# A change to a kernel

A Trainium2 kernel in Tile for eight cores. Each change is traced through the code before it is run; then its result is given, and at the end why.

## The inputs

From the reference program:

~~~python
kernel_name = 'mk_seq_preln_d1_jaxref_r8_a76617'
~~~

The reference program's inputs, by name, type and shape, before any split over the cores:

~~~text
L0_attn_x: bfloat16 [8, 512, 128]
L0_attn_Wq: bfloat16 [128, 128]
L0_attn_bq: bfloat16 [128]
L0_attn_Wk: bfloat16 [128, 128]
L0_attn_bk: bfloat16 [128]
L0_attn_Wv: bfloat16 [128, 128]
L0_attn_bv: bfloat16 [128]
L0_attn_Wo: bfloat16 [128, 128]
L0_attn_bo: bfloat16 [128]
L0_attn_head_mask: bfloat16 [16]
L0_ffn_Wfc_s: bfloat16 [128, 512]
L0_ffn_bfc_s: bfloat16 [512]
L0_ffn_Wproj_s: bfloat16 [512, 128]
L0_ffn_bproj_s: bfloat16 [128]
L0_ffn_Wr: bfloat16 [128, 8]
L0_ffn_Wfc: bfloat16 [8, 128, 512]
L0_ffn_bfc: bfloat16 [8, 512]
L0_ffn_Wproj: bfloat16 [8, 512, 128]
L0_ffn_bproj: bfloat16 [8, 128]
~~~

## The kernel

This version passes the check below.

~~~python
import concourse.bass as bass
import concourse.tile as tile
from concourse import mybir
import numpy as np
import ml_dtypes
from concourse.masks import make_identity
_N_CORES = 8
F32 = mybir.dt.float32
BF16 = mybir.dt.bfloat16
I32 = mybir.dt.int32
U32 = mybir.dt.uint32
ALU = mybir.AluOpType
ACT = mybir.ActivationFunctionType
PSUM = bass.MemoryType.PSUM
H, D, C = 16, 8, 128
T = 512
NT = 4
E = 8
NE = E + 1
HID = 512
EPS = 1e-5
SCALE = 1.0 / (8.0 ** 0.5)
SHIFT = 72.0 / SCALE
Z_LO, Z_HI, Z_FLOOR = 4e-31, 3e36, 1e-34
K_LO = -80.0 / SCALE
(O_INDK, O_INDQ, O_PERM, O_GM, O_BC, O_SEL, O_HS, O_EIO, O_RM) = (
    0, 512, 1024, 1152, 1156, 1164, 1168, 1184, 1192)
N_CONST = 1196
def _constants():
    p = np.arange(128)
    a = np.zeros((128, N_CONST), np.float32)
    h, d = p // 8, p % 8
    g, j = h // 4, h % 4
    r = p % 32
    a[p, O_INDK + 128 * g + 32 * j + 8] = -0.5
    a[p, O_INDQ + 128 * g + 32 * j + 9] = -0.5
    a[p, O_PERM + 32 * j + d] = 1.0
    for k in range(4):
        a[g == k, O_GM + k] = 1.0
        a[p == 32 * k + 8, O_SEL + k] = -1.0
    a[r == 9, O_BC : O_BC + 4] = 1.0
    a[r == 8, O_BC + 4 : O_BC + 8] = 1.0
    a[r == 9, O_BC + 4 : O_BC + 8] = SHIFT
    a[p, O_HS + h] = 1.0
    a[r < 8, O_RM] = 1.0
    a[:, O_EIO : O_EIO + 8] = np.arange(8)
    return a.astype(ml_dtypes.bfloat16)
def input_shard_spec():
    return {"L0_attn_x": (("core_a", "core_b", "hbm"), None, None)}
def kernel(tc, ins, outs):
    nc = tc.nc
    out = outs[0][:, :, :]
    ins = {k: v[tuple(slice(None) for _ in v.shape)] for k, v in ins.items()}
    x = ins["L0_attn_x"]
    Wfc, Wproj = ins["L0_ffn_Wfc"], ins["L0_ffn_Wproj"]
    consts_t = nc.inline_tensor(_constants(), name="consts_t")
    consts = consts_t[:, :]
    with (
        tc.tile_pool(name="const", bufs=1) as cst,
        tc.tile_pool(name="work", bufs=1) as wk,
        tc.tile_pool(name="ptile", bufs=7) as pp,
        tc.tile_pool(name="htile", bufs=6) as hp,
        tc.tile_pool(name="small", bufs=2) as sm,
        tc.tile_pool(name="ps", bufs=1, space=PSUM) as psP,
    ):
        last = [None]
        def mm(*args, **kw):
            last[0] = nc.tensor.matmul(*args, **kw)
        def transpose(*args):
            last[0] = nc.tensor.transpose(*args)
        def behind(fn, *args):
            with tc.issue_after(last[0].ins):
                fn(*args)
        count = [0]
        def ps(shape, dt, bank):
            count[0] += 1
            return psP.tile(shape, dt, name=f"ps{count[0]}", offset=2048 * bank)
        zero = cst.tile([128, T], BF16, name="zero")
        nc.vector.memset(zero[:], 0.0)
        mhalf = cst.tile([128, NT], F32, name="mhalf")
        nc.vector.memset(mhalf[:], -0.5)
        kz = cst.tile([128, H, T], BF16, name="kz")
        nc.vector.memset(kz[:, 0:4, :], 0.0)
        identt = cst.tile([128, 128], BF16, name="ident")
        make_identity(nc, identt[:])
        ident = identt[:]
        x_sb = cst.tile([128, NT, C], BF16, name="x_sb")
        nc.sync.dma_start(out=x_sb[:], in_=x[0].rearrange("(p n) c -> p n c", n=NT))
        wnat = cst.tile([128, 4, C], BF16, name="wnat")
        nc.scalar.dma_start(out=wnat[:, 1, :], in_=ins["L0_attn_Wk"][:, :])
        nc.sync.dma_start(out=wnat[:, 0, :], in_=ins["L0_attn_Wq"][:, :])
        cb = cst.tile([128, N_CONST], BF16, name="cb")
        bqk = cst.tile([128, 2], BF16, name="bqk")
        nc.scalar.dma_start(out=bqk[:, 0:1], in_=ins["L0_attn_bk"].rearrange("(p o) -> p o", o=1))
        nc.sync.dma_start(out=bqk[:, 1:2], in_=ins["L0_attn_bq"].rearrange("(p o) -> p o", o=1))
        nc.scalar.dma_start(out=cb[:], in_=consts)
        nc.sync.dma_start(out=wnat[:, 2, :], in_=ins["L0_attn_Wv"][:, :])
        bv_b = cst.tile([128, C], BF16, name="bv_b")
        nc.sync.dma_start(out=bv_b[:], in_=ins["L0_attn_bv"].partition_broadcast(128))
        nc.sync.dma_start(out=wnat[:, 3, :], in_=ins["L0_attn_Wo"][:, :])
        bo_b = cst.tile([128, C], BF16, name="bo_b")
        nc.sync.dma_start(out=bo_b[:], in_=ins["L0_attn_bo"].partition_broadcast(128))
        hm = cst.tile([128, H], BF16, name="hm")
        nc.sync.dma_start(out=hm[:], in_=ins["L0_attn_head_mask"].partition_broadcast(128))
        wfc = cst.tile([128, NE, HID], BF16, name="wfc")
        w0b = cst.tile([128, NE, HID], BF16, name="w0b")
        wpj = cst.tile([128, NE, 4, C], BF16, name="wpj")
        wr = cst.tile([128, E], BF16, name="wr")
        wr0 = cst.tile([128, E], BF16, name="wr0")
        bpj = cst.tile([128, C], BF16, name="bpj")
        nc.gpsimd.memset(bpj[:], 0.0)
        nc.sync.dma_start(out=wr[:], in_=ins["L0_ffn_Wr"][:, :])
        nc.sync.dma_start(out=wr0[:], in_=ins["L0_ffn_Wr"][0, :].partition_broadcast(128))
        nc.sync.dma_start(out=bpj[0:E, :], in_=ins["L0_ffn_bproj"][:, :])
        nc.sync.dma_start(out=bpj[E:NE, :], in_=ins["L0_ffn_bproj_s"].rearrange("(o c) -> o c", o=1))
        nc.sync.dma_start(out=wfc[:, 0, :], in_=ins["L0_ffn_Wfc_s"][:, :])
        nc.sync.dma_start(out=wfc[:, 1:NE, :], in_=Wfc.rearrange("e c h -> c e h"))
        nc.sync.dma_start(out=w0b[:, 0, :], in_=ins["L0_ffn_Wfc_s"][0, :].partition_broadcast(128))
        nc.sync.dma_start(out=w0b[:, 1:NE, :], in_=Wfc[:, 0, :].partition_broadcast(128))
        nc.sync.dma_start(
            out=wpj[:, 0, :, :], in_=ins["L0_ffn_Wproj_s"].rearrange("(p j) c -> p j c", j=4)
        )
        nc.sync.dma_start(
            out=wpj[:, 1:NE, :, :], in_=Wproj.rearrange("e (p j) c -> p e j c", j=4)
        )
        wpad = cst.tile([128, 2, H, 32], BF16, name="wpad")
        nc.gpsimd.memset(wpad[:, 1], 0.0)
        nc.gpsimd.memset(wpad[:, 0], 0.0)
        ones = cst.tile([128, 128], BF16, name="ones")
        nc.gpsimd.memset(ones[:], 1.0)
        warm = ps([128, T], F32, 3)
        for i in range(6):
            nc.tensor.matmul(warm[:], lhsT=zero[:, 0:128], rhs=zero[:], start=True, stop=True)
        xh = wk.tile([128, NT, C], BF16, name="xh")
        xT = wk.tile([128, T], BF16, name="xT")
        wT = cst.tile([128, 4, C], BF16, name="wT")
        bqkf = cst.tile([128, 2], F32, name="bqkf")
        bmask = cst.tile([128, 2, 4], BF16, name="bmask")
        bias0 = wk.tile([128, 2, 4], F32, name="bias0")
        def ln_stats(src, n, tagn):
            st = sm.tile([128, n, 6], F32, name="st" + tagn)
            mv = sm.tile([128, n, 2], F32, name="mv" + tagn)
            for i in range(n):
                nc.vector.bn_stats(st[:, i, :], src[:, i, :])
            for i in range(n):
                nc.vector.bn_aggr(mv[:, i, :], st[:, i, :])
            rstd = sm.tile([128, n], F32, name="rstd" + tagn)
            nc.gpsimd.tensor_scalar(rstd[:], mv[:, :, 1], EPS, None, ALU.add)
            pw_inst = nc.gpsimd.tensor_tensor(rstd[:], rstd[:], mhalf[:, 0:n], ALU.pow)
            return mv, rstd, pw_inst
        def ln_apply(dst, src, n, stats):
            mv, rstd, _ = stats
            for i in range(n):
                nc.vector.tensor_scalar(
                    dst[:, i, :], src[:, i, :], mv[:, i, 0:1], rstd[:, i : i + 1], ALU.subtract, ALU.mult
                )
        def wtrans(idx, bank):
            pw = ps([128, len(idx), C], BF16, bank)
            for k, i in enumerate(idx):
                nc.tensor.transpose(pw[:, k, :], wnat[:, i, :], ident)
            return pw
        def xtrans(hf):
            px = ps([128, 2, C], BF16, 4 + hf)
            for k in range(2):
                nc.tensor.transpose(px[:, k, :], xh[:, 2 * hf + k, :], ident)
            nc.vector.tensor_copy(xT[:, 256 * hf : 256 * hf + 256], px[:].rearrange("p n c -> p (n c)"))
        lna = ln_stats(x_sb[:, 0:2, :], 2, "a")
        with tc.issue_after(lna[2].ins):
            lnb = ln_stats(x_sb[:, 2:4, :], 2, "b")
        pow_b = lnb[2]
        ln_apply(xh[:, 0:2, :], x_sb[:, 0:2, :], 2, lna)
        pw = wtrans((1, 0), 7)
        warm2 = ps([128, T], F32, 3)
        for i in range(10):
            nc.tensor.matmul(warm2[:, 0:256], lhsT=zero[:, 0:128], rhs=zero[:, 0:256], start=True, stop=True)
        nc.scalar.activation(wT[:, 0:2, :], pw[:], ACT.Copy)
        with tc.issue_after(pow_b.ins):
            nc.gpsimd.tensor_copy(bqkf[:], bqk[:])
        nc.scalar.activation(wpad[:, 0:2, :, 0:8], wT[:, 0:2, :].rearrange("c w (h d) -> c w h d", d=D), ACT.Copy)
        xtrans(0)
        ln_apply(xh[:, 2:4, :], x_sb[:, 2:4, :], 2, lnb)
        for i in range(2):
            bm_inst = nc.gpsimd.tensor_scalar(
                bmask[:, i, :], cb[:, O_GM : O_GM + 4], bqkf[:, i : i + 1], None, ALU.mult
            )
        def biases():
            pb0 = ps([128, 8], F32, 6)
            nc.tensor.matmul(
                pb0[:], lhsT=cb[:, O_PERM : O_PERM + 128], rhs=bmask[:].rearrange("p a b -> p (a b)"),
                start=True, stop=True,
            )
            nc.vector.tensor_tensor(
                bias0[:].rearrange("p a b -> p (a b)"), pb0[:], cb[:, O_BC : O_BC + 8], ALU.add
            )
        qT = wk.tile([128, 4, T], BF16, name="qT")
        kT = wk.tile([128, 4, T], BF16, name="kT")
        sq = [wk.tile([128, 2, 256], BF16, name=f"sq{hf}") for hf in range(2)]
        def padded(dst, w, g, cols, first):
            lw = wpad[:, w, 4 * g : 4 * g + 4, :].rearrange("c h d -> c (h d)")
            mm(dst, lhsT=lw, rhs=xT[:, cols], start=first, stop=False, skip_group_check=True)
        def aug(dst, w, g, hf, last):
            o_ = (O_INDK, O_INDQ)[w] + 128 * g
            nc.tensor.matmul(dst, lhsT=cb[:, o_ : o_ + 128], rhs=sq[hf][:, w, :], start=False, stop=last,
                             skip_group_check=True)
        def evac(w, g, cols, src, eng):
            dst = (kT, qT)[w][:, g, cols]
            b = bias0[:, w, g : g + 1]
            if eng is nc.scalar:
                return nc.scalar.activation(dst, src, ACT.Identity, bias=b, scale=1.0)
            return eng.tensor_scalar(dst, src, b, None, ALU.add)
        with tc.issue_after(bm_inst.ins):
            for g in range(1, 4):
                kz_inst = nc.gpsimd.memset(kz[:, 4 * g : 4 * g + 4, :], 0.0)
        def first_half(hf):
            cols = slice(256 * hf, 256 * hf + 256)
            pk = []
            for w in range(2):
                qk = ps([128, 256], F32, 4 * hf + w)
                nc.tensor.matmul(qk[:], lhsT=wT[:, w, :], rhs=xT[:, cols], start=True, stop=True)
                nc.scalar.activation(
                    sq[hf][:, w, :], qk[:], ACT.Square, bias=bqkf[:, w : w + 1], scale=1.0
                )
            for w in range(2):
                pk.append(ps([128, 256], F32, (2, 6)[hf] + w))
                padded(pk[w][:], w, 0, cols, True)
            if hf == 0:
                with tc.issue_after(last[0].ins):
                    biases()
            for w in range(2):
                aug(pk[w][:], w, 0, hf, True)
                ev = evac(w, 0, cols, pk[w][:], nc.scalar if (hf == 0 and w == 1) else nc.vector)
                if w == 0:
                    spread(0, cols, [nc.vector] * 4)
            return ev
        spread_inst = [None]
        def spread(g, cols, engs):
            for j in range(4):
                rows = slice(32 * j, 32 * j + 32)
                spread_inst[0] = engs[j].tensor_copy(kz[rows, 4 * g + j, cols], kT[rows, g, cols])
        xtrans(1)
        ev0 = first_half(0)
        with tc.issue_after(ev0.ins):
            first_half(1)
        full = slice(0, T)
        def qkgroup(g):
            for w in range(2):
                pk = ps([128, T], F32, 6 + w)
                padded(pk[:], w, g, full, True)
                for hf in range(2):
                    aug(pk[:, 256 * hf : 256 * hf + 256], w, g, hf, hf == 1)
                evac(w, g, full, pk[:], nc.vector)
            spread(g, full, [nc.vector] * 4)
        v_aug = cst.tile([128, NT, H, 10], BF16, name="v_aug")
        v_sb = wk.tile([128, NT, C], BF16, name="v_sb")
        kmin = wk.tile([128, 4], F32, name="kmin")
        kms = wk.tile([128, 4, 4], BF16, name="kms")
        wkey = wk.tile([128, 4, NT, 4], F32, name="wkey")
        sel = cb[:, O_SEL : O_SEL + 4]
        def values():
            pw2 = wtrans((2, 3), 6)
            nc.vector.tensor_copy(wT[:, 2:4, :], pw2[:])
            pv = ps([128, NT, C], F32, 7)
            for n in range(NT):
                nc.tensor.matmul(
                    pv[:, n, :], lhsT=xT[:, n * 128 : (n + 1) * 128], rhs=wT[:, 2, :], start=True, stop=True
                )
            nc.vector.tensor_tensor(
                v_sb[:], pv[:], bv_b[:].unsqueeze(1).to_broadcast([128, NT, C]), ALU.add
            )
        def weights(gs):
            n = len(gs)
            pkw = ps([128, n, NT, 4], F32, 7)
            for i, g in enumerate(gs):
                nc.vector.tensor_reduce(kmin[:, g : g + 1], kT[:, g, :], mybir.AxisListType.X, ALU.min)
                nc.vector.tensor_scalar(kms[:, g, :], sel, kmin[:, g : g + 1], -1.0, ALU.mult, ALU.mult)
                nc.tensor.matmul(
                    pkw[:, i], lhsT=ones[:], rhs=kms[:, g, :].unsqueeze(1).to_broadcast([128, NT, 4]),
                    start=(i == 0), stop=False, skip_group_check=True,
                )
                for kt in range(NT):
                    nc.tensor.matmul(
                        pkw[:, i, kt, :], lhsT=kT[:, g, kt * 128 : (kt + 1) * 128], rhs=sel,
                        start=False, stop=(i == n - 1 and kt == NT - 1), skip_group_check=True,
                    )
            g0 = gs[0]
            nc.scalar.activation(wkey[:, g0 : g0 + n], pkw[:], ACT.Exp, scale=SCALE)
            for g in gs:
                nc.vector.tensor_tensor(
                    v_aug[:, :, 4 * g : 4 * g + 4, 0:8],
                    v_sb[:, :, 32 * g : 32 * g + 32].rearrange("p n (h d) -> p n h d", d=D),
                    wkey[:, g].unsqueeze(3).to_broadcast([128, NT, 4, D]),
                    ALU.mult,
                )
                nc.vector.tensor_copy(v_aug[:, :, 4 * g : 4 * g + 4, 8], wkey[:, g])
        def fold():
            with tc.issue_after(kz_inst.ins):
                nc.gpsimd.tensor_tensor(wr[:], wr[:], wr0[:], ALU.subtract)
                for e in range(NE):
                    nc.gpsimd.tensor_tensor(wfc[:, e, :], wfc[:, e, :], w0b[:, e, :], ALU.subtract)
            nc.sync.dma_start(out=wfc[0:1, 0, :], in_=ins["L0_ffn_bfc_s"].rearrange("(o h) -> o h", o=1))
            nc.sync.dma_start(
                out=wfc[0:1, 1:NE, :], in_=ins["L0_ffn_bfc"].rearrange("(o e) h -> o e h", o=1)
            )
        pieces = [(0, (0, 1)), (1, (0,)), (1, (1,))]
        mine = [wk.tile([128, len(q), C], BF16, name=f"mine{i}") for i, (_, q) in enumerate(pieces)]
        every = [wk.tile([128, 8, len(q) * C], BF16, name=f"every{i}") for i, (_, q) in enumerate(pieces)]
        state = [dict() for _ in range(2)]
        slot = [0]
        def sexp(hf, m, jp, kp, tag="p"):
            q0 = hf * 256
            s = ps([128, 4, 256], F32, 2 * (slot[0] % 3))
            slot[0] += 1
            for k2 in range(2):
                for b in range(2):
                    j = 2 * jp + b
                    kt = 2 * kp + k2
                    nc.tensor.matmul(
                        s[:, 2 * b + k2, :],
                        lhsT=kz[:, 4 * m + j, kt * 128 : (kt + 1) * 128],
                        rhs=qT[:, m, q0 : q0 + 256],
                        start=True,
                        stop=True,
                    )
            if tag == "p":
                p = pp.tile([128, 4, 256], BF16, name="p", tag="p")
            else:
                p = wk.tile([128, 4, 256], BF16, name=tag)
            nc.scalar.activation(p[:], s[:], ACT.Exp, scale=SCALE)
            return p
        def pvmul(hf, m, jp, kp, p):
            if "o" not in state[hf]:
                state[hf]["o"] = ps([128, 2, H, 9], F32, 6)
            o = state[hf]["o"]
            for b in range(2):
                h = 4 * m + 2 * jp + b
                for k2 in range(2):
                    for qt in range(2):
                        nc.tensor.matmul(
                            o[:, qt, h, :],
                            lhsT=p[:, 2 * b + k2, qt * 128 : (qt + 1) * 128],
                            rhs=v_aug[:, 2 * kp + k2, h, 0:9],
                            start=m == 0 and jp == 0 and kp == 0 and b == 0 and k2 == 0 and qt == 0,
                            stop=m == 3 and jp == 1 and kp == 1 and b == 1 and k2 == 1 and qt == 1,
                            skip_group_check=True,
                        )
        def attention(hf, m0, m1):
            for m in range(m0, m1):
                for jp in range(2):
                    for kp in range(2):
                        pvmul(hf, m, jp, kp, sexp(hf, m, jp, kp))
        gbf = [cst.tile([128, 2, C], BF16, name=f"gbf{hf}") for hf in range(2)]
        with tc.issue_after(kz_inst.ins):
            for hf in range(2):
                nc.gpsimd.memset(gbf[hf][:], 0.0)
                nc.gpsimd.memset(gbf[hf][:, :, E : E + 1], 1.0)
        sfx = [""]
        okc = wk.tile([128, 3], F32, name="okc")
        kok = wk.tile([128, 4], F32, name="kok")
        one4 = cst.tile([128, 4], F32, name="one4")
        nc.gpsimd.memset(one4[:], 1.0)
        flag = wk.tile([128, 16], BF16, name="flag")
        flags = wk.tile([128, 8, 16], BF16, name="flags")
        def check_rows():
            nc.vector.scalar_tensor_tensor(
                kok[:], kmin[:], K_LO, one4[:], ALU.is_ge, ALU.mult, accum_out=okc[:, 2:3]
            )
            okn = sm.tile([128, 1], F32, name="okn")
            nc.vector.tensor_reduce(okn[:], okc[:], mybir.AxisListType.X, ALU.add)
            bad = sm.tile([128, 1], BF16, name="bad")
            nc.vector.tensor_scalar(bad[:], okn[:], -1.0, float(4 * H + 4), ALU.mult, ALU.add)
            pf = ps([128, 1], F32, 7)
            mm(pf[:], lhsT=ones[:], rhs=bad[:], start=True, stop=True)
            nc.vector.tensor_scalar(flag[:], pf[:].to_broadcast([128, 16]), 1.0, None, ALU.min)
        def chain(hf):
            o = state[hf]["o"]
            zc = sm.tile([128, 2, H], F32, name="zc")
            nc.vector.tensor_scalar(zc[:], o[:, :, :, 8], Z_FLOOR, None, ALU.max)
            rz = sm.tile([128, 2, H], F32, name="rz")
            nc.vector.reciprocal(rz[:], zc[:])
            on = sm.tile([128, 2, H, D], BF16, name="on")
            for qt in range(2):
                nc.vector.tensor_tensor(
                    on[:, qt],
                    o[:, qt, :, 0:8],
                    rz[:, qt, :].unsqueeze(2).to_broadcast([128, H, D]),
                    ALU.mult,
                )
            yield
            zt = sm.tile([128, 2, H], F32, name="zt")
            nc.vector.tensor_scalar(zt[:], zc[:], Z_HI, None, ALU.is_le)
            nc.vector.scalar_tensor_tensor(
                zt[:], zc[:], Z_LO, zt[:], ALU.is_ge, ALU.mult, accum_out=okc[:, hf : hf + 1]
            )
            yield from finish(hf, on)
        def finish(hf, on):
            po = ps([128, 2, C], BF16, 7)
            for qt in range(2):
                transpose(po[:, qt, :], on[:, qt].rearrange("p h d -> p (h d)"), ident)
            oT = sm.tile([128, 2, C], BF16, name="oT")
            nc.vector.tensor_copy(oT[:], po[:])
            yield
            pa = ps([128, 2, C], F32, 7)
            for qt in range(2):
                mm(pa[:, qt, :], lhsT=oT[:, qt, :], rhs=woT[:], start=True, stop=True)
            acc = wk.tile([128, 2, C], F32, name=f"acc{hf}{sfx[0]}")
            nc.vector.tensor_tensor(acc[:], pa[:], xb[:, 2 * hf : 2 * hf + 2, :], ALU.add)
            x2 = sm.tile([128, 2, C], BF16, name="x2")
            nc.vector.memset(x2[:, :, 0:1], 1.0)
            ln_apply(x2[:, :, 1:], acc[:, :, 1:], 2, ln_stats(acc, 2, "c"))
            yield
            p2 = ps([128, 2, C], BF16, 7)
            for qt in range(2):
                transpose(p2[:, qt, :], x2[:, qt, :], ident)
            x2T = wk.tile([128, 256], BF16, name=f"x2T{hf}{sfx[0]}")
            nc.vector.tensor_copy(x2T[:], p2[:].rearrange("p a c -> p (a c)"))
            state[hf].update(acc=acc, x2T=x2T)
            yield
            pl = ps([128, 2, E], F32, 7)
            for qt in range(2):
                mm(
                    pl[:, qt, :], lhsT=x2T[:, qt * 128 : (qt + 1) * 128], rhs=wr[:], start=True, stop=True
                )
            mx = sm.tile([128, 2, 8], F32, name="mx")
            ix = sm.tile([128, 2, 8], U32, name="ix")
            for qt in range(2):
                nc.vector.max(mx[:, qt, :], pl[:, qt, :])
            df = sm.tile([128, 2], F32, name="df")
            nc.vector.tensor_tensor(df[:], mx[:, :, 0], mx[:, :, 1], ALU.subtract)
            th = sm.tile([128, 2], F32, name="th")
            nc.scalar.activation(th[:], df[:], ACT.Tanh, scale=0.5)
            for qt in range(2):
                nc.vector.max_index(ix[:, qt, :], mx[:, qt, :], pl[:, qt, :])
            ixf = sm.tile([128, 2, 2], F32, name="ixf")
            nc.vector.tensor_copy(ixf[:], ix[:, :, 0:2])
            eq = sm.tile([128, 2, 2, E], F32, name="eq")
            nc.vector.tensor_tensor(
                eq[:],
                cb[:, O_EIO : O_EIO + E].unsqueeze(1).unsqueeze(1).to_broadcast([128, 2, 2, E]),
                ixf[:].unsqueeze(3).to_broadcast([128, 2, 2, E]),
                ALU.is_equal,
            )
            w12 = sm.tile([128, 2, 2], F32, name="w12")
            nc.vector.tensor_scalar(w12[:, :, 0], th[:], 0.5, 0.5, ALU.mult, ALU.add)
            nc.vector.tensor_scalar(w12[:, :, 1], th[:], -0.5, 0.5, ALU.mult, ALU.add)
            nc.vector.tensor_tensor(eq[:], eq[:], w12[:].unsqueeze(3).to_broadcast([128, 2, 2, E]), ALU.mult)
            gate = wk.tile([128, 2, E], F32, name=f"gate{hf}{sfx[0]}")
            nc.vector.tensor_tensor(gate[:], eq[:, :, 0, :], eq[:, :, 1, :], ALU.add)
            nc.vector.tensor_copy(gbf[hf][:, :, 0:E], gate[:])
            yield
            pg = ps([128, 2, C], BF16, 7)
            for qt in range(2):
                transpose(pg[:, qt, :], gbf[hf][:, qt, :], ident)
            gT = wk.tile([128, 2, C], BF16, name=f"gT{hf}{sfx[0]}")
            nc.vector.tensor_copy(gT[:], pg[:])
            yield
            pb = ps([128, 2, C], F32, 7)
            for qt in range(2):
                mm(pb[:, qt, :], lhsT=gT[:, qt, :], rhs=bpj[:], start=True, stop=True)
            acc = state[hf]["acc"]
            nc.vector.tensor_tensor(acc[:], pb[:], acc[:], ALU.add)
            state[hf].update(gate=gate)
        fslot = [0]
        def fc(unit):
            pc, e, js = unit
            hf, qts = pieces[pc]
            w = 128 * len(qts)
            x2T = state[hf]["x2T"][:, 128 * qts[0] : 128 * qts[0] + w]
            f = ps([128, len(js), w], F32, fslot[0] % 4)
            fslot[0] += 1
            wv = wfc[:, e, :].rearrange("c (p j) -> c j p", j=4)
            for i, j in enumerate(js):
                mm(f[:, i, :], lhsT=wv[:, j, :], rhs=x2T, start=True, stop=True)
            h = hp.tile([128, len(js), w], BF16, name="h", tag="h")
            nc.scalar.activation(h[:], f[:], ACT.Gelu_apprx_tanh)
            hs[unit] = h
        pslot = [0]
        hs = {}
        def proj(unit):
            pc, e, js = unit
            hf, qts = pieces[pc]
            h = hs[unit]
            acc, gate = state[hf]["acc"], state[hf].get("gate")
            if js[0] == 0:
                hs["pr"] = ps([128, len(qts), C], F32, 4 + pslot[0] % 3)
                pslot[0] += 1
            pr = hs["pr"]
            for k in range(len(qts)):
                for i, j in enumerate(js):
                    mm(
                        pr[:, k, :],
                        lhsT=h[:, i, k * 128 : (k + 1) * 128],
                        rhs=wpj[:, e, j, :],
                        start=(j == 0 and k == 0),
                        stop=(j == 3 and k == len(qts) - 1),
                        skip_group_check=True,
                    )
            if js[-1] != 3:
                return
            for k, qt in enumerate(qts):
                dst = mine[pc][:, k, :] if e == NE - 1 else acc[:, qt, :]
                if e == 0:
                    nc.vector.tensor_tensor(dst, pr[:, k, :], acc[:, qt, :], ALU.add)
                else:
                    nc.vector.scalar_tensor_tensor(
                        dst, pr[:, k, :], gate[:, qt, e - 1 : e], acc[:, qt, :], ALU.mult, ALU.add
                    )
        woT = cst.tile([128, C], BF16, name="woT")
        hmx = cst.tile([128, 1], F32, name="hmx")
        hsel = cst.tile([128, H], F32, name="hsel")
        order = [(jp, kp) for kp in range(2) for jp in range(2)]
        psa = [sexp(0, 0, jp, kp) for jp, kp in order]
        qkgroup(1)
        psb = [sexp(1, 0, jp, kp, tag=f"pb{jp}{kp}") for jp, kp in order]
        values()
        weights((0,))
        qkgroup(2)
        qkgroup(3)
        weights((1, 2, 3))
        for (jp, kp), p in zip(order, psa):
            pvmul(0, 0, jp, kp, p)
        xb = wk.tile([128, NT, C], F32, name="xb")
        with tc.issue_after(kz_inst.ins):
            nc.gpsimd.tensor_tensor(xb[:], x_sb[:], bo_b[:].unsqueeze(1).to_broadcast([128, NT, C]), ALU.add)
        with tc.issue_after(spread_inst[0].ins):
            nc.vector.scalar_tensor_tensor(
                hsel[:], hm[:], 1.0, cb[:, O_HS : O_HS + H], ALU.mult, ALU.mult, accum_out=hmx[:]
            )
        nc.vector.tensor_scalar(woT[:], wT[:, 3, :], hmx[:], None, ALU.mult)
        fold()
        attention(0, 1, 4)
        for _ in chain(0):
            pass
        for (jp, kp), p in zip(order, psb):
            pvmul(1, 0, jp, kp, p)
        attention(1, 1, 4)
        units = [(0, e, js) for e in range(NE) for js in ((0, 1), (2, 3))]
        units += [(pc, e, (0, 1, 2, 3)) for pc in (1, 2) for e in range(NE)]
        step = chain(1)
        next(step)
        fc(units[0])
        for unit in units[1:4]:
            behind(fc, unit)
        for _ in range(2):
            behind(next, step)
        chain_at = (7, 9, 14, 16)
        for i, unit in enumerate(units):
            if i in chain_at:
                behind(next, step, None)
            if i == 11:
                behind(check_rows)
            behind(proj, unit)
            if i + 4 < len(units):
                behind(fc, units[i + 4])
        ov = out.rearrange("r (p n) c -> p r (n c)", n=NT)
        def exchange(cc):
            for i in range(len(pieces)):
                cc.remote_dma_broadcast_einops(
                    every[i][:],
                    mine[i][:].rearrange("p n c -> p (n c)"),
                    remote_sem=cc.sems[i],
                    repeat="R p f -> S p R f",
                )
            for i in range(len(pieces)):
                cc.wait_inc(cc.sems[i], 16, acquire=[every[i][:]])
        def store():
            for i, (hf, qts) in enumerate(pieces):
                n = 2 * hf + qts[0]
                nc.sync.dma_start(out=ov[:, :, C * n : C * (n + len(qts))], in_=every[i][:])
        with tc.collective(
            replica_groups=[list(range(8))],
            shared_outs=[e[:] for e in every] + [flags[:]],
            sems=len(pieces) + 1,
        ) as cc:
            cc.remote_dma_broadcast_einops(
                flags[:], flag[:], remote_sem=cc.sems[len(pieces)], repeat="R p f -> S p R f"
            )
            cc.wait_inc(cc.sems[len(pieces)], 16, acquire=[flags[:]])
            exchange(cc)
        nbad = wk.tile([1, 1], F32, name="nbad")
        nc.vector.tensor_reduce(nbad[:], flags[0:1, :, 0], mybir.AxisListType.X, ALU.add)
        nbadi = wk.tile([1, 1], I32, name="nbadi")
        nc.vector.tensor_copy(nbadi[:], nbad[:])
        store()
        again = nc.values_load(nbadi[0:1, 0:1], min_val=0, max_val=8)
        with tc.If(again > 0):
            sfx[0] = "s"
            kzr = wk.tile([128, T], BF16, name="kzr")
            rmk = wk.tile([128, 1], F32, name="rmk")
            nc.vector.tensor_copy(rmk[:], cb[:, O_RM : O_RM + 1])
            ons = [wk.tile([128, 2, H, D], BF16, name=f"ons{hf}") for hf in range(2)]
            nsl = 0
            for h in range(H):
                nc.vector.tensor_scalar(kzr[:], kz[:, h, :], rmk[:], None, ALU.mult)
                for n in range(NT):
                    b = 2 * (nsl % 2)
                    nsl += 1
                    sc = ps([128, T], F32, b)
                    nc.tensor.matmul(
                        sc[:], lhsT=qT[:, h // 4, n * 128 : (n + 1) * 128], rhs=kzr[:], start=True, stop=True
                    )
                    m = sm.tile([128, 2], F32, name="rowmax")
                    nc.vector.tensor_reduce(m[:, 0:1], sc[:], mybir.AxisListType.X, ALU.max)
                    nc.vector.tensor_scalar(m[:, 1:2], m[:, 0:1], -SCALE, None, ALU.mult)
                    pe = sm.tile([128, T], BF16, name="pexp")
                    zs = sm.tile([128, 2], F32, name="zsum")
                    nc.scalar.activation(
                        pe[:], sc[:], ACT.Exp, bias=m[:, 1:2], scale=SCALE, accum_out=zs[:, 0:1]
                    )
                    pt = ps([128, NT, 128], BF16, b + 1)
                    for k in range(NT):
                        nc.tensor.transpose(pt[:, k, :], pe[:, k * 128 : (k + 1) * 128], ident)
                    pts = sm.tile([128, NT, 128], BF16, name="ptsb")
                    nc.vector.tensor_copy(pts[:], pt[:])
                    ot = ps([128, D], F32, 4 + nsl % 2)
                    for k in range(NT):
                        nc.tensor.matmul(
                            ot[:], lhsT=pts[:, k, :], rhs=v_sb[:, k, D * h : D * h + D],
                            start=(k == 0), stop=(k == NT - 1),
                        )
                    nc.vector.reciprocal(zs[:, 1:2], zs[:, 0:1])
                    nc.vector.tensor_scalar(ons[n // 2][:, n % 2, h, :], ot[:], zs[:, 1:2], None, ALU.mult)
            for hf in range(2):
                for _ in finish(hf, ons[hf]):
                    pass
            for unit in units:
                fc(unit)
                proj(unit)
            with tc.collective(
                replica_groups=[list(range(8))], shared_outs=[e[:] for e in every], sems=len(pieces)
            ) as cc:
                exchange(cc)
            store()
~~~

## The check

Each version is built for the chip and then run in the instruction-level simulator with its race detector on. The run must end, and the outputs must be finite and agree with the reference within bounds. A version can fail by a data race, a semaphore race, a deadlock, NaN or inf, wrong values, a read of memory that it has not written, or a refusal by the build. The simulator fills memory that was never written with NaN and refuses most reads of bytes that still belong to an earlier tile. Tile gives a tile its slot at its first write; tiles of one tag take their slots in the order in which the code first writes them, while other ready work may be reordered; a deadlock over slots is found when the kernel is built.

## Change 1, to the kernel above

~~~diff
--- before.py
+++ after.py
@@ -58,7 +58,7 @@
     with (
         tc.tile_pool(name="const", bufs=1) as cst,
         tc.tile_pool(name="work", bufs=1) as wk,
-        tc.tile_pool(name="ptile", bufs=7) as pp,
+        tc.tile_pool(name="ptile", bufs=9) as pp,
         tc.tile_pool(name="htile", bufs=6) as hp,
         tc.tile_pool(name="small", bufs=2) as sm,
         tc.tile_pool(name="ps", bufs=1, space=PSUM) as psP,
@@ -157,12 +157,12 @@
         def wtrans(idx, bank):
             pw = ps([128, len(idx), C], BF16, bank)
             for k, i in enumerate(idx):
-                nc.tensor.transpose(pw[:, k, :], wnat[:, i, :], ident)
+                transpose(pw[:, k, :], wnat[:, i, :], ident)
             return pw
         def xtrans(hf):
             px = ps([128, 2, C], BF16, 4 + hf)
             for k in range(2):
-                nc.tensor.transpose(px[:, k, :], xh[:, 2 * hf + k, :], ident)
+                transpose(px[:, k, :], xh[:, 2 * hf + k, :], ident)
             nc.vector.tensor_copy(xT[:, 256 * hf : 256 * hf + 256], px[:].rearrange("p n c -> p (n c)"))
         lna = ln_stats(x_sb[:, 0:2, :], 2, "a")
         with tc.issue_after(lna[2].ins):
@@ -185,7 +185,7 @@
             )
         def biases():
             pb0 = ps([128, 8], F32, 6)
-            nc.tensor.matmul(
+            mm(
                 pb0[:], lhsT=cb[:, O_PERM : O_PERM + 128], rhs=bmask[:].rearrange("p a b -> p (a b)"),
                 start=True, stop=True,
             )
@@ -200,7 +200,7 @@
             mm(dst, lhsT=lw, rhs=xT[:, cols], start=first, stop=False, skip_group_check=True)
         def aug(dst, w, g, hf, last):
             o_ = (O_INDK, O_INDQ)[w] + 128 * g
-            nc.tensor.matmul(dst, lhsT=cb[:, o_ : o_ + 128], rhs=sq[hf][:, w, :], start=False, stop=last,
+            mm(dst, lhsT=cb[:, o_ : o_ + 128], rhs=sq[hf][:, w, :], start=False, stop=last,
                              skip_group_check=True)
         def evac(w, g, cols, src, eng):
             dst = (kT, qT)[w][:, g, cols]
@@ -216,7 +216,7 @@
             pk = []
             for w in range(2):
                 qk = ps([128, 256], F32, 4 * hf + w)
-                nc.tensor.matmul(qk[:], lhsT=wT[:, w, :], rhs=xT[:, cols], start=True, stop=True)
+                mm(qk[:], lhsT=wT[:, w, :], rhs=xT[:, cols], start=True, stop=True)
                 nc.scalar.activation(
                     sq[hf][:, w, :], qk[:], ACT.Square, bias=bqkf[:, w : w + 1], scale=1.0
                 )
@@ -242,14 +242,14 @@
         with tc.issue_after(ev0.ins):
             first_half(1)
         full = slice(0, T)
-        def qkgroup(g):
-            for w in range(2):
-                pk = ps([128, T], F32, 6 + w)
-                padded(pk[:], w, g, full, True)
-                for hf in range(2):
-                    aug(pk[:, 256 * hf : 256 * hf + 256], w, g, hf, hf == 1)
-                evac(w, g, full, pk[:], nc.vector)
-            spread(g, full, [nc.vector] * 4)
+        def qkgroup(g, w):
+            pk = ps([128, T], F32, 6 + w)
+            padded(pk[:], w, g, full, True)
+            for hf in range(2):
+                aug(pk[:, 256 * hf : 256 * hf + 256], w, g, hf, hf == 1)
+            evac(w, g, full, pk[:], nc.vector)
+            if w == 0:
+                spread(g, full, [nc.vector] * 4)
         v_aug = cst.tile([128, NT, H, 10], BF16, name="v_aug")
         v_sb = wk.tile([128, NT, C], BF16, name="v_sb")
         kmin = wk.tile([128, 4], F32, name="kmin")
@@ -259,9 +259,10 @@
         def values():
             pw2 = wtrans((2, 3), 6)
             nc.vector.tensor_copy(wT[:, 2:4, :], pw2[:])
+        def values2():
             pv = ps([128, NT, C], F32, 7)
             for n in range(NT):
-                nc.tensor.matmul(
+                mm(
                     pv[:, n, :], lhsT=xT[:, n * 128 : (n + 1) * 128], rhs=wT[:, 2, :], start=True, stop=True
                 )
             nc.vector.tensor_tensor(
@@ -273,12 +274,12 @@
             for i, g in enumerate(gs):
                 nc.vector.tensor_reduce(kmin[:, g : g + 1], kT[:, g, :], mybir.AxisListType.X, ALU.min)
                 nc.vector.tensor_scalar(kms[:, g, :], sel, kmin[:, g : g + 1], -1.0, ALU.mult, ALU.mult)
-                nc.tensor.matmul(
+                mm(
                     pkw[:, i], lhsT=ones[:], rhs=kms[:, g, :].unsqueeze(1).to_broadcast([128, NT, 4]),
                     start=(i == 0), stop=False, skip_group_check=True,
                 )
                 for kt in range(NT):
-                    nc.tensor.matmul(
+                    mm(
                         pkw[:, i, kt, :], lhsT=kT[:, g, kt * 128 : (kt + 1) * 128], rhs=sel,
                         start=False, stop=(i == n - 1 and kt == NT - 1), skip_group_check=True,
                     )
@@ -305,29 +306,33 @@
         mine = [wk.tile([128, len(q), C], BF16, name=f"mine{i}") for i, (_, q) in enumerate(pieces)]
         every = [wk.tile([128, 8, len(q) * C], BF16, name=f"every{i}") for i, (_, q) in enumerate(pieces)]
         state = [dict() for _ in range(2)]
-        slot = [0]
-        def sexp(hf, m, jp, kp, tag="p"):
+        order = [(jp, kp) for kp in range(2) for jp in range(2)]
+        tiles = [(hf, 0, jp, kp) for hf in range(2) for jp, kp in order]
+        tiles += [(hf, m, jp, kp) for hf in range(2) for m in range(1, 4) for jp, kp in order]
+        ptile = {}
+        def sexp(i):
+            hf, m, jp, kp = tiles[i]
             q0 = hf * 256
-            s = ps([128, 4, 256], F32, 2 * (slot[0] % 3))
-            slot[0] += 1
+            s = ps([128, 4, 256], F32, 2 * (i % 3))
             for k2 in range(2):
                 for b in range(2):
-                    j = 2 * jp + b
                     kt = 2 * kp + k2
-                    nc.tensor.matmul(
+                    mm(
                         s[:, 2 * b + k2, :],
-                        lhsT=kz[:, 4 * m + j, kt * 128 : (kt + 1) * 128],
+                        lhsT=kz[:, 4 * m + 2 * jp + b, kt * 128 : (kt + 1) * 128],
                         rhs=qT[:, m, q0 : q0 + 256],
                         start=True,
                         stop=True,
                     )
-            if tag == "p":
+            if 4 <= i < 8:
+                p = wk.tile([128, 4, 256], BF16, name=f"pb{i}")
+            else:
                 p = pp.tile([128, 4, 256], BF16, name="p", tag="p")
-            else:
-                p = wk.tile([128, 4, 256], BF16, name=tag)
             nc.scalar.activation(p[:], s[:], ACT.Exp, scale=SCALE)
-            return p
-        def pvmul(hf, m, jp, kp, p):
+            ptile[i] = p
+        def pvmul(i):
+            hf, m, jp, kp = tiles[i]
+            p = ptile[i]
             if "o" not in state[hf]:
                 state[hf]["o"] = ps([128, 2, H, 9], F32, 6)
             o = state[hf]["o"]
@@ -335,19 +340,14 @@
                 h = 4 * m + 2 * jp + b
                 for k2 in range(2):
                     for qt in range(2):
-                        nc.tensor.matmul(
+                        mm(
                             o[:, qt, h, :],
                             lhsT=p[:, 2 * b + k2, qt * 128 : (qt + 1) * 128],
                             rhs=v_aug[:, 2 * kp + k2, h, 0:9],
-                            start=m == 0 and jp == 0 and kp == 0 and b == 0 and k2 == 0 and qt == 0,
-                            stop=m == 3 and jp == 1 and kp == 1 and b == 1 and k2 == 1 and qt == 1,
+                            start=i in (0, 4) and b == 0 and k2 == 0 and qt == 0,
+                            stop=i in (19, 31) and b == 1 and k2 == 1 and qt == 1,
                             skip_group_check=True,
                         )
-        def attention(hf, m0, m1):
-            for m in range(m0, m1):
-                for jp in range(2):
-                    for kp in range(2):
-                        pvmul(hf, m, jp, kp, sexp(hf, m, jp, kp))
         gbf = [cst.tile([128, 2, C], BF16, name=f"gbf{hf}") for hf in range(2)]
         with tc.issue_after(kz_inst.ins):
             for hf in range(2):
@@ -465,7 +465,7 @@
             hf, qts = pieces[pc]
             w = 128 * len(qts)
             x2T = state[hf]["x2T"][:, 128 * qts[0] : 128 * qts[0] + w]
-            f = ps([128, len(js), w], F32, fslot[0] % 4)
+            f = ps([128, len(js), w], F32, (4, 5, 0, 1)[fslot[0] % 4])
             fslot[0] += 1
             wv = wfc[:, e, :].rearrange("c (p j) -> c j p", j=4)
             for i, j in enumerate(js):
@@ -481,7 +481,7 @@
             h = hs[unit]
             acc, gate = state[hf]["acc"], state[hf].get("gate")
             if js[0] == 0:
-                hs["pr"] = ps([128, len(qts), C], F32, 4 + pslot[0] % 3)
+                hs["pr"] = ps([128, len(qts), C], F32, (2, 3, 6)[pslot[0] % 3])
                 pslot[0] += 1
             pr = hs["pr"]
             for k in range(len(qts)):
@@ -507,45 +507,62 @@
         woT = cst.tile([128, C], BF16, name="woT")
         hmx = cst.tile([128, 1], F32, name="hmx")
         hsel = cst.tile([128, H], F32, name="hsel")
-        order = [(jp, kp) for kp in range(2) for jp in range(2)]
-        psa = [sexp(0, 0, jp, kp) for jp, kp in order]
-        qkgroup(1)
-        psb = [sexp(1, 0, jp, kp, tag=f"pb{jp}{kp}") for jp, kp in order]
-        values()
-        weights((0,))
-        qkgroup(2)
-        qkgroup(3)
-        weights((1, 2, 3))
-        for (jp, kp), p in zip(order, psa):
-            pvmul(0, 0, jp, kp, p)
+        def late():
+            with tc.issue_after(spread_inst[0].ins):
+                nc.vector.scalar_tensor_tensor(
+                    hsel[:], hm[:], 1.0, cb[:, O_HS : O_HS + H], ALU.mult, ALU.mult, accum_out=hmx[:]
+                )
+            nc.vector.tensor_scalar(woT[:], wT[:, 3, :], hmx[:], None, ALU.mult)
         xb = wk.tile([128, NT, C], F32, name="xb")
         with tc.issue_after(kz_inst.ins):
             nc.gpsimd.tensor_tensor(xb[:], x_sb[:], bo_b[:].unsqueeze(1).to_broadcast([128, NT, C]), ALU.add)
-        with tc.issue_after(spread_inst[0].ins):
-            nc.vector.scalar_tensor_tensor(
-                hsel[:], hm[:], 1.0, cb[:, O_HS : O_HS + H], ALU.mult, ALU.mult, accum_out=hmx[:]
-            )
-        nc.vector.tensor_scalar(woT[:], wT[:, 3, :], hmx[:], None, ALU.mult)
         fold()
-        attention(0, 1, 4)
-        for _ in chain(0):
-            pass
-        for (jp, kp), p in zip(order, psb):
-            pvmul(1, 0, jp, kp, p)
-        attention(1, 1, 4)
         units = [(0, e, js) for e in range(NE) for js in ((0, 1), (2, 3))]
         units += [(pc, e, (0, 1, 2, 3)) for pc in (1, 2) for e in range(NE)]
-        step = chain(1)
-        next(step)
-        fc(units[0])
-        for unit in units[1:4]:
-            behind(fc, unit)
+        half = [chain(0), chain(1)]
+        def seg(hf):
+            next(half[hf], None)
+        after = {i: [] for i in range(32)}
+        after[0] = [(qkgroup, 1, 0)]
+        after[1] = [(qkgroup, 1, 1)]
+        after[2] = [(values,), (values2,)]
+        after[3] = [(weights, (0,))]
+        after[4] = [(qkgroup, 2, 0)]
+        after[5] = [(qkgroup, 2, 1)]
+        after[6] = [(qkgroup, 3, 0)]
+        after[7] = [(qkgroup, 3, 1), (weights, (1, 2, 3))]
+        backlog = [0, 1, 2, 3] + list(range(8, 20))
+        for i in range(8, 20):
+            for _ in range(2 if i < 12 else 1):
+                after[i].append((pvmul, backlog.pop(0)))
+        after[12].append((late,))
+        after[19].append((seg, 0))
+        after[20] = [(seg, 0)]
+        after[21] = [(seg, 0), (pvmul, 4), (pvmul, 5)]
+        after[22] = [(pvmul, 6), (pvmul, 7)]
+        after[23] = [(pvmul, 20), (pvmul, 21)]
+        after[24] = [(pvmul, 22), (pvmul, 23)]
+        after[25] = [(seg, 0), (pvmul, 24)]
+        after[26] = [(seg, 0), (pvmul, 25), (pvmul, 26)]
+        after[27] = [(pvmul, 27)]
+        after[28] = [(pvmul, 28)]
+        after[29] = [(seg, 0), (pvmul, 29), (fc, units[0]), (fc, units[1])]
+        after[30] = [(seg, 0), (pvmul, 30), (fc, units[2]), (fc, units[3])]
+        after[31] = [(pvmul, 31), (seg, 1)]
+        sexp(0)
+        behind(sexp, 1)
+        behind(sexp, 2)
+        for i in range(32):
+            if i + 3 < 32:
+                behind(sexp, i + 3)
+            for fn, *args in after[i]:
+                behind(fn, *args)
         for _ in range(2):
-            behind(next, step)
+            behind(seg, 1)
         chain_at = (7, 9, 14, 16)
         for i, unit in enumerate(units):
             if i in chain_at:
-                behind(next, step, None)
+                behind(seg, 1)
             if i == 11:
                 behind(check_rows)
             behind(proj, unit)
~~~

### Trace

1. Diff in order.
 - `ptile` pool 7 to 9 slots of tag p.
 - `wtrans`, `xtrans`, `biases`, `aug`, `first_half`, `values`, `weights` now go through `mm`/`transpose`, which only update `last[0]`.
 - `qkgroup(g)` becomes `qkgroup(g, w)`, banks 6 and 7; `values` is split, `values2` in bank 7.
 - `sexp`/`pvmul` take an index into `tiles`; s in banks `2 * (i % 3)`; o in bank 6; the start/stop conditions are rewritten; `attention` goes.
 - `fc` banks become (4,5,0,1), `proj` banks (2,3,6).
 - `late` holds the hsel/woT work; `xb` and `fold` are traced earlier; `chain(0)` and `chain(1)` are stepped by `seg` from the `after` table.

2. Space. A p tile is 4·256·2 = 2048 bytes per partition, so the pool grows 4096 bytes. The `wk` pb tiles stay four, as pb4 to pb7, with distinct names. Large items: kz 16384, three weight tiles 27648, pp 18432, every 8192, pb 8192, kT and qT 8192, hp 6144; with the rest the total is near 140 KiB. The Trainium skill's SBUF page gives about 208 KiB usable, so space is ample.

3. `last[0]`. Can `behind` meet None or the wrong engine? `sexp(0)` runs without `behind`, and `mm` has run long before it. Every recorded instruction is a TensorE one, and each edge points to an earlier traced instruction, so the edges form no cycle. A block with only vector work (`late`, the first `seg`) simply has no TensorE instruction to tie.

4. Tile list. 0..3 are hf 0, m 0; 4..7 hf 1, m 0; 8..19 hf 0, m 1..3; 20..31 hf 1, m 1..3. Loop trip i traces `sexp(i + 3)`, then `after[i]`. Is kz/qT written before each score? m 0 comes from `first_half`. Tile 8 is traced at i=5; `qkgroup(1,0)` and `(1,1)` at 0 and 1. Tile 12 at i=9; group 2 at 4, 5. Tile 16 at i=13; group 3 at 6, 7. `spread` runs under `w == 0`, right after the evac into kT, and w=1 fills qT. All sources precede their reads.

5. Values. `values` (i=2) writes wT[:,2:4] through bank 6 and `values2` reads wT[:,2]; `weights((0,))` at i=3 needs v_sb and kT group 0, both traced. `weights((1,2,3))` follows `(qkgroup, 3, 1)` at i=7, so kT groups 1..3 exist. The first `pvmul` is at i=8. v_aug columns 0..8 are written for all heads and the read is `0:9`. No unwritten bytes are read.

6. Slots of tag p. Before any pvmul at i=8 the written tiles are 0..3 and 8..11, eight in nine slots. i=8 frees 0, 1; i=9 adds 12 (seven live) and frees 2, 3; i=10 adds 13 (six live) and frees 8, 9. The backlog has 16 entries: 2·4 + 8·1 = 16, so i=19 pops 19. Later, at i=23 tiles 20..26 are live, seven; after `(pvmul, 20), (pvmul, 21)` five remain. i=31 ends with 31. Since the code order never needs more than nine, every slot release is traced before the write that needs it. Does a deadlock arise? No: each waiting first write depends only on earlier instructions.

7. Accumulation in o. hf 0 order is 0,1,2,3,8..19; start at i=0, stop at 19. hf 1 order is 4,5,6,7 (i=21, 22), then 20..31; start at 4, stop at 31. The Trainium skill's PSUM page says `first_mm` clears the bits of the whole bank and later unflagged matmuls overwrite clear columns, then add. o is 2·16·9·4 = 1152 bytes, one bank. Each head and qt column gets four contributions (kp × k2), whatever order jp and kp take.

8. Could o of hf 1 overwrite o of hf 0 in bank 6 too early? `after[19]` runs `pvmul 19`, then `seg 0`, whose reads `o[:, :, :, 8]` and `o[:, qt, :, 0:8]` are the last uses of that tile; segment two uses zc and on. `pvmul 4` at i=21 is traced after, and its first write waits for the old tile's release. Earlier bank 6 users (pb0, pk, pw2) all precede i=8.

9. Bank 7 from the loop on: `qkgroup(·,1)`, pv, pkw, then the chain tiles, each evacuated in its own segment. `check_rows` at unit 11 sits between chain segments at 9 and 14, when no bank 7 tile is open.

10. Segments of `chain(0)`: yields after on, oT, x2, x2T, gate, gT, then the end, seven steps. `seg 0` calls: 19, 20, 21, 25, 26, 29, 30, seven. x2T is ready at 25, before `fc, units[0]` at 29; acc gets its bias at 30, before the first `proj`; gate at 26. `late` at i=12 writes woT before segment three at 21; its `spread_inst[0]` is the group 3 spread at i=6. xb and wr are traced before the loop.

11. Segments of `chain(1)`: one at 31, two by `behind(seg, 1)`, four at units 7, 9, 14, 16: seven. `fc(units[18])` is called at i=14 and needs x2T[1], made at 7. `proj` of unit 18 needs gate (9) and acc (16). okc columns 0 and 1 are written at segment two of each chain, before `check_rows`. The two chains do not overlap in traced order, as chain 0 ends at 30, so two `sm` slots suffice.

12. New fc/proj banks. Does f in bank 4 hit a live score? The last scores are 29 → 4-5, 30 → 0-1, 31 → 2-3, all traced by i=28. fc 0, 1 take 4, 5; fc 2, 3 take 0, 1, each traced after the Exp that reads there. The first proj takes 2, then 3, then 6, where o of hf 1 was last read at `seg 1` in `after[31]`. f is 2·256·4 = 2048 or 4·128·4 = 2048 bytes, one bank. f and pr bank sets are disjoint. h has four live in six slots.

13. `fold` earlier: GpSimd subtracts, then the DMA into row 0 of wfc, are traced before every fc, and wr before its read at i=26. In the `If` block `fslot` and `pslot` go on in the same disjoint sets; sc/pt/ot use 0 to 5, and earlier tiles there are finished.

14. Weighing: no fault was found. The riskiest new access is `pvmul 4` into bank 6 beside chain 0's reads, closed by `after[19].append((seg, 0))` coming two trips earlier. The forecast is that the version passes.

Verdict before the run: it passes the check (chance of passing: 88 in 100).

### Result

The version passed the check.

## Why change 1 passed

A near version deadlocked:

~~~text
concourse.bass_interp.DeadlockException: Deadlock detected!
Tile ps35_473 (needed by I-474, InstMatmult from kernel.py::68) is waiting for a slot of tag 'offset=12288 bytes=2048 bufs=1 align_bytes=32' of pool 'ps' (bufs=1); all of that tag's slots are held by ps31_423.
If the tiles on a line above must be live at the same time, raise bufs= for their tag or give some of them another tag.
If tiles on the same bytes must be live at the same time, give one of them other bytes, for example with offset= or a larger ring window.
Core 0, ins I-475, InstMatmult from kernel.py::68 deadlocked waiting for instruction I-474, InstMatmult from kernel.py::68 to start in instruction I-475
[cut]
~~~

From that version to this one:

~~~diff
--- before.py
+++ after.py
@@ -59,5 +59,5 @@
         tc.tile_pool(name="const", bufs=1) as cst,
         tc.tile_pool(name="work", bufs=1) as wk,
-        tc.tile_pool(name="ptile", bufs=7) as pp,
+        tc.tile_pool(name="ptile", bufs=9) as pp,
         tc.tile_pool(name="htile", bufs=6) as hp,
         tc.tile_pool(name="small", bufs=2) as sm,
@@ -523,5 +523,5 @@
         def seg(hf):
             next(half[hf], None)
-        after = {i: [(pvmul, i)] for i in range(8, 20)}
+        after = {i: [] for i in range(32)}
         after[0] = [(qkgroup, 1, 0)]
         after[1] = [(qkgroup, 1, 1)]
@@ -529,11 +529,12 @@
         after[3] = [(weights, (0,))]
         after[4] = [(qkgroup, 2, 0)]
-        after[5] = [(qkgroup, 2, 1), (pvmul, 0)]
-        after[6] = [(weights, (1,)), (pvmul, 1), (pvmul, 2)]
-        after[7] = [(qkgroup, 3, 0), (pvmul, 3)]
-        after[8].append((qkgroup, 3, 1))
-        after[11].append((weights, (2,)))
-        after[13].append((weights, (3,)))
-        after[14].append((late,))
+        after[5] = [(qkgroup, 2, 1)]
+        after[6] = [(qkgroup, 3, 0)]
+        after[7] = [(qkgroup, 3, 1), (weights, (1, 2, 3))]
+        backlog = [0, 1, 2, 3] + list(range(8, 20))
+        for i in range(8, 20):
+            for _ in range(2 if i < 12 else 1):
+                after[i].append((pvmul, backlog.pop(0)))
+        after[12].append((late,))
         after[19].append((seg, 0))
         after[20] = [(seg, 0)]
~~~

The place most easily broken is PSUM bank 6. `state[hf]["o"] = ps([128, 2, H, 9], F32, 6)` stays open from `pvmul(0)` until the last reads of it in the first `seg` of `chain(0)`, at `after[19]`. `qkgroup(g, 0)` needs the same bank through `pk = ps([128, T], F32, 6 + w)`, and the bank has one slot.

In this version `after[6] = [(qkgroup, 3, 0)]` is the last such user. The first `pvmul` comes from `backlog` at i=8, so `o` opens on a bank whose tiles are all finished.

The near version had `(pvmul, 0)` in `after[5]` and `(qkgroup, 3, 0)` in `after[7]`. Counting `ps` calls, `ps31` is the `o` opened at i=5 and `ps35` is the `pk` of group 3 at i=7. The message says the same: `ps35_473` waits for 'offset=12288' (2048·6), held by `ps31_423`. `o` is freed only after the `pvmul` of tiles 16 to 19, and those need group 3. The wait is therefore a cycle, and I-475 waits behind I-474.

The rule is one slot per bank tag, stated by the message; the cycle is in the code. The near version gives no program for a chip.

The trace in hindsight. Step 8 decided it, with "Earlier bank 6 users (pb0, pk, pw2) all precede i=8": the last is `qkgroup(3, 0)` at i=6. Step 14 names another access as riskiest, `pvmul 4` beside the chain's reads, whose closing line also holds. Recounted: eight p tiles live at most, seven `seg` calls for each chain, and tiles 12 and 16 traced at i=9 and i=13. Two clauses are inexact, without harm. Step 11 says that `proj` of unit 18 needs gate, but that unit has `e` 0 and reads only `acc`; gate of half 1 is first used at unit 19. Step 1 says that both chains are stepped from the `after` table, but `chain(1)` takes only its first step there, as step 11 counts. Step 2's "near 140 KiB" is an estimate: the items it lists sum to 93184 bytes, and the pass shows only that the total fits. The build settles the doubt of step 6, a deadlock over slots; the pass settles that of step 12 for the simulator only.

To carry over. When a schedule table is reordered, list for every one-slot PSUM bank the trip where each tile opens and the trip of its last read, and check that no other tile of that bank is first written between them.
